# A change to a kernel

A Trainium2 kernel in raw Bass. Each change is traced through the code before it is run; then its result is given, and at the end why.

## The inputs

The reference program's inputs, by name, type and shape:

~~~text
x: float32 [8, 112, 256]
ctx_1024: float32 [8, 375, 256]
mask_1xSxS2_ik0: int32 [1, 112, 375]
mask_BxSxS2_ik1: int32 [8, 112, 375]
g_xattn: float32 [4]
g_ffn: float32 [4]
L0_xattn_qkv_w: float32 [768, 256]
L0_xattn_qkv_b: float32 [768]
L0_xattn_sa_out_w: float32 [256, 256]
L0_xattn_sa_out_b: float32 [256]
L0_xattn_in_proj_w: float32 [768, 256]
L0_xattn_in_proj_b: float32 [768]
L0_xattn_mha_out_w: float32 [256, 256]
L0_xattn_mha_out_b: float32 [256]
L0_xattn_lin1_w: float32 [1024, 256]
L0_xattn_lin1_b: float32 [1024]
L0_xattn_lin2_w: float32 [256, 1024]
L0_xattn_lin2_b: float32 [256]
L0_xattn_ln1_g: float32 [256]
L0_xattn_ln1_b: float32 [256]
L0_xattn_ln2_g: float32 [256]
L0_xattn_ln2_b: float32 [256]
L0_xattn_ln3_g: float32 [256]
L0_xattn_ln3_b: float32 [256]
L0_ffn_W_r: float32 [256, 256]
L0_ffn_W_k: float32 [256, 256]
L0_ffn_W_v: float32 [256, 256]
L0_ffn_mu_r: float32 [256]
L0_ffn_mu_k: float32 [256]
L1_xattn_Wq: float32 [256, 128]
L1_xattn_bq: float32 [128]
L1_xattn_Wk: float32 [256, 128]
L1_xattn_bk: float32 [128]
L1_xattn_Wv: float32 [256, 128]
L1_xattn_bv: float32 [128]
L1_xattn_Wo: float32 [128, 256]
L1_xattn_bo: float32 [256]
L1_ffn_gate_w: float32 [16, 256]
L1_ffn_Wg: float32 [16, 512, 256]
L1_ffn_Wu: float32 [16, 512, 256]
L1_ffn_Wd: float32 [16, 256, 512]
L1_ffn_Ws_g: float32 [512, 256]
L1_ffn_Ws_u: float32 [512, 256]
L1_ffn_Ws_d: float32 [256, 512]
L2_xattn_Wq: float32 [256, 256]
L2_xattn_bq: float32 [256]
L2_xattn_Wk: float32 [256, 256]
L2_xattn_bk: float32 [256]
L2_xattn_Wv: float32 [256, 256]
L2_xattn_bv: float32 [256]
L2_xattn_Wo: float32 [256, 256]
L2_xattn_bo: float32 [256]
L2_ffn_ln1_w: float32 [2, 256]
L2_ffn_ln1_b: float32 [2, 256]
L2_ffn_ln2_w: float32 [2, 256]
L2_ffn_ln2_b: float32 [2, 256]
L2_ffn_wq: float32 [2, 256, 256]
L2_ffn_wk: float32 [2, 256, 256]
L2_ffn_wv: float32 [2, 256, 256]
L2_ffn_wo: float32 [2, 256, 256]
L2_ffn_bq: float32 [2, 256]
L2_ffn_bk: float32 [2, 256]
L2_ffn_bv: float32 [2, 256]
L2_ffn_bo: float32 [2, 256]
L2_ffn_gate_w: float32 [2, 256, 8]
L2_ffn_gate_b: float32 [2, 8]
L2_ffn_e_w1: float32 [2, 8, 256, 1024]
L2_ffn_e_b1: float32 [2, 8, 1024]
L2_ffn_e_w2: float32 [2, 8, 1024, 256]
L2_ffn_e_b2: float32 [2, 8, 256]
L3_xattn_w_q: float32 [256, 1024]
L3_xattn_w_k: float32 [256, 1024]
L3_xattn_w_v: float32 [256, 1024]
L3_xattn_w_o: float32 [1024, 256]
L3_ffn_w_gate: float32 [1024, 256]
L3_ffn_w_up: float32 [1024, 256]
L3_ffn_w_down: float32 [256, 1024]
~~~

## The kernel

This version passes the check below. Parts that the changes do not touch are left out, as marked.

~~~python
from contextlib import ExitStack
import numpy as np
import concourse.bass as bass
from concourse import mybir
F32 = mybir.dt.float32
BF16 = mybir.dt.bfloat16
I32 = mybir.dt.int32
U32 = mybir.dt.uint32
ALU = mybir.AluOpType
ACT = mybir.ActivationFunctionType
AX_X = mybir.AxisListType.X
B, T, C = 8, 112, 256
S2 = 375
P = 128
KC = C // P
LANES = 4
ITERS = B // LANES
TOP2 = 2
PAIRS = B * TOP2
SEQ_ITEMS = LANES * TOP2
# ... lines 21 to 26 left out
E2, FF = 8, 1024
# ... lines 28 to 44 left out
    def at(self, it, r=0, j=0):
        return self.sem, it * (self.times * self.lanes) + (self.base + r * self.lanes + j + 1)
# ... lines 47 to 61 left out
    def __init__(self, tiles, heads, d, keys, key_tiles, wq, wk, wv, bq=None, bk=None, bv=None,
                 mask=None, guard=False, masked=None, by_parity=None, q_rows=None, turned=None):
        self.tiles, self.heads, self.d, self.keys, self.key_tiles = tiles, heads, d, keys, key_tiles
# ... lines 65 to 85 left out
def flamingo(nc, A, out):
    ctx = ExitStack()
    with ctx:
# ... lines 89 to 93 left out
        def phase(turns, one=(), lanes=LANES, **times):
            return phase_signals(known, make, turns, one, lanes, times)
        psum = ctx.enter_context(nc.psum_tensor("psum", [P, 8, 512], F32))
        bank = [psum[:, i, :] for i in range(8)]
        bank_s, bank_t = bank[0:4], bank[4:8]
        bank_bf = [b.bitcast(BF16) for b in bank]
        X = sb("x_state", [T, B, C])
# ... lines 101 to 105 left out
        cols = sb("columns", [P, sum(COLS.values()) ])
# ... lines 107 to 126 left out
        one_col = sb("one_column", [P, 1])
# ... lines 128 to 135 left out
        tok_slot = sb("token_slots", [T, PAIRS], U32)
# ... lines 137 to 147 left out
        LB = 4864
        arena = sb("arena", [P, LANES * LB])
        at = {"n": 0}
# ... lines 151 to 184 left out
        off = {}
# ... lines 186 to 239 left out
        tinies = [tiny, three(arena[0:T, off["w"] + 1024:off["w"] + 1024 + 20 * LANES], 20)]
# ... lines 241 to 244 left out
        gate_rows = [[arena[0:E2, j * LB + at_:j * LB + at_ + T] for j in range(LANES)]
                     for at_ in (off["s"], off["c"] + 520)]
        gate_rows_all = [lanes[0:E2, :, at_:at_ + T] for at_ in (off["s"], off["c"] + 520)]
        acc_pairs = [[lanes[0:T, 2 * h:2 * h + 2, off["w"] + 256 + it * C:off["w"] + 256 + (it + 1) * C]
                      for h in range(2)] for it in range(ITERS)]
        h2w = [three(arena[:, j * LB + off["c"]:j * LB + off["c"] + 2 * KC * T], 2) for j in range(LANES)]
        n = off["c"] + 72
        hrow = [three(arena[0:T, j * LB + n:j * LB + n + 2 * C], 2) for j in range(LANES)]
        n += 2 * C
        picks = arena[0:T, n:n + P].rearrange("t (g e) -> t g e", e=E2)
        picks_of = arena[0:T, n:n + P].rearrange("t (b k e) -> t b k e", k=TOP2, e=E2)
        before = arena[0:T, LB + n:LB + n + T]
        steps = arena[0:1, LB + n + T:LB + n + T + 30]
        groups_before = arena[:, 2 * LB + n:2 * LB + n + P]
        n += 3 * LB
        chunks_before = arena[0:E2, n:n + P]
        chunks_upto, whole = arena[0:E2, n + P:n + P + E2], arena[0:E2, n + P + E2:n + P + E2 + MAX_OF]
        of_expert = arena[:, n + P + 15:n + P + 15 + E2]
        assert n + P + 15 + E2 <= 3 * LB + off["w"]
        count = arena[:, 2048:2048 + T]
        place = arena[0:T, LB + 2048:LB + 2048 + P].rearrange("t (g e) -> t g e", e=E2)
        placef = arena[0:T, 2 * LB + 2048:2 * LB + 2048 + PAIRS]
        fill, used = arena[0:E2, 3 * LB + 2048:3 * LB + 2048 + MAX_OF], arena[0:E2, 3 * LB + 2060:3 * LB + 2061]
        held = arena[0:1, 3 * LB + 2100:3 * LB + 2100 + 240].rearrange("o (c e) -> o c e", e=E2)
# ... lines 269 to 275 stand in the diff
        tok_hid = [arena[:, s * LB + 2048:s * LB + 2048 + 8 * P] for s in range(2)]
        tok_x = [arena[:, (2 + s) * LB + 2048:(2 + s) * LB + 2048 + C] for s in range(2)]
        tok_xT = [three(arena[:, (2 + s) * LB + 2048 + C:(2 + s) * LB + 2048 + 2 * C], 2) for s in range(2)]
        tok_y = [arena[:, (2 + s % 2) * LB + 2048 + (2 + s // 2) * C:(2 + s % 2) * LB + 2048 + (3 + s // 2) * C]
                 for s in range(TOK_SLOTS)]
        tok_got = stream[0:T, 4096:8192].rearrange("t (i j k c) -> t i j k c", i=ITERS, j=LANES, k=TOP2)
# ... lines 282 to 287 left out
        def row(name, n=T):
# ... lines 289 to 291 left out
        NORM_A, NORM_B, NORM_A2, NORM_B2 = range(4)
        def f_norms(l):
            return (0, 2, 4, 5) if l == 0 else (0, 1, 2, 3)
        def norm_counts(n, of_x=1):
            m = n - of_x
            return dict(stats_done=m, var_ready=m, veps_ready=2 * m, rstd_ready=2 * m, normed=n)
# ... lines 298 to 319 left out
        af = [Attention(2, 8, 16, T, 1, w_f[l][0], w_f[l][1], w_f[l][2], f"f{l}_bq", f"f{l}_bk",
# ... lines 321 to 324 left out
        one = ("rstd_ready", "veps_ready")
        use = {k: n * ITERS for n, k in enumerate(("l0x", "l0f", "l1x", "rt", "l2x", "f0", "l3x", "l3f"))}
# ... lines 327 to 335 left out
        two = dict(lanes=2)
        p_ex = phase(E1 // EX_SLOTS, gu_out=1, e_gelu=1, e_hid=1, e_out=1, e_kept=1, lanes=EX_SLOTS)
        p_sh = phase(B // 2, gu_out=1, e_gelu=1, e_hid=1, e_out=1, added=1, **two)
        p_l2x = phase(ITERS, one, **norm_counts(1), turned=1, xT_ready=1, proj_out=1, x_added=1,
# ... lines 340 to 351 left out
        p_m.append(phase(ITERS, lanes=1, gu_out=2 * SEQ_ITEMS, e_gelu=2 * SEQ_ITEMS,
                         e_out=SEQ_ITEMS, added=SEQ_ITEMS))
# ... lines 354 to 377 left out
        s_route, s_rmm, s_tokadd, s_scat, s_zero, s_rconst, s_tid, s_picks, s_wo0 = (make(n) for n in (
# ... lines 379 to 406 left out
        def x_norm(v, k, p, it, dst):
            wait_first(v, s_xrstd, it + (use[k] + 1))
            for j in range(LANES):
                b = it * LANES + j
                v.tensor_scalar(dst(j), x_at(it, j), x_mean[:, bass.ds(b, 1)], x_rstd[:, bass.ds(b, 1)],
                                ALU.subtract, ALU.mult).then_inc(p["normed"].sem, 1)
        def x_stats_ahead(v, k, p, it):
            x_stats(v, it + (use[k] + 1), (ITERS - 1) - it, lambda j: p["x_added"].at(it - 1, 0, j))
        def norm_stats(v, p, it, r, src, ready=None):
# ... lines 416 to 423 left out
        def norm_rstd(g, p, it, r):
            for h in range(2):
                wait_first(g, *p["var_ready"].at(it, r, 2 * h + 1))
                of = slice(2 * h, 2 * h + 2)
                g.tensor_scalar(veps[:, of], mv[:, of, 1], EPS, None, ALU.add).then_inc(p["veps_ready"].sem, 1)
                g.wait_ge(*p["veps_ready"].at(it, 2 * r + h))
                g.tensor_tensor(rstd[:, of], veps[:, of], minus_half[0:T, of], ALU.pow).then_inc(p["rstd_ready"].sem, 1)
        def norm_apply(v, p, it, r, src, dst):
            for j in range(LANES):
                if j % 2 == 0:
                    v.wait_ge(*p["rstd_ready"].at(it, 2 * r + j // 2))
                v.tensor_scalar(dst(j), src(j), mv[:, j, 0:1], rstd[:, j:j + 1], ALU.subtract,
                                ALU.mult).then_inc(p["normed"].sem, 1)
# ... lines 437 to 439 left out
        def turn(pe, p, it, r, rn, src, idle=0, free=None):
            keep_busy(pe, bank_t[3], idle)
            for j in range(LANES):
                if free is not None and free(j) is not None:
                    pe.wait_ge(*free(j))
                pe.wait_ge(*p["normed"].at(it, rn, j))
# ... lines 446 to 449 left out
        def keep_turned(act, p, it, r):
            for j in range(LANES):
                act.wait_ge(*p["turned"].at(it, r, j))
                act.copy(xT[j], three(bank_t[j][:, 0:2 * T], 2)).then_inc(p["xT_ready"].sem, 1)
# ... lines 454 to 480 left out
        def keys_ahead(pe, a, p, it, js, keys_ready, keys_out):
            for j in js:
                pe.wait_ge(*keys_ready(it, j))
# ... lines 484 to 487 left out
        def keep_keys_ahead(act, a, p, it, js, keys_out):
            for j in js:
                act.wait_ge(*keys_out.at(0, j))
                if a.bk is None:
                    last = act.copy(kT[j][:, 0:a.keys], keys_bank(j)[:, 0:a.keys])
                else:
# ... lines 494 to 500 stand in the diff
                    if free is not None:
                        pe.wait_ge(*free(j))
                    pe.wait_ge(*p["xT_ready"].at(it, rx, j))
                    if keys_ready is not None:
                        pe.wait_ge(*keys_ready(it, j))
                else:
                    pe.wait_ge(*p["rowmin_ready"].at(it, m * a.steps - 1, j))
                k = keys_of(j)
                if m or j >= ahead:
                    matmuls(pe, bank_s[j][:, 0:a.keys], [(a.wk[:, c, f], k[:, c, :]) for c in range(KC)])
                matmuls(pe, bank_s[j][:, Q_AT:Q_AT + T], [(a.wq[:, c, f], xT[j][:, c, :]) for c in range(KC)])\
                    .then_inc(p["kq_out"].sem, 1)
            def values_of(m, j):
# ... lines 514 to 516 left out
                k = keys_of(j)
# ... lines 518 to 522 left out
            def scores_of(r):
                m, s = r // a.steps, r % a.steps
                for j in range(LANES):
                    rows = a.rows(s, j)
                    if s == 0:
                        pe.wait_ge(*p["q_ready"].at(it, m, j))
                        if m == 0 and j < ahead:
                            pe.wait_ge(*p["k_ready"].at(it, 0, j))
                    else:
                        pe.wait_ge(*p["rowmin_ready"].at(it, r - 1, j))
                    if a.whole_pairs:
                        lhs, rhs = qT[j][rows, 0, :], split[j][rows, :, :]
# ... lines 535 to 540 stand in the diff
                m, s = r // a.steps, r % a.steps
                if s:
                    pe.wait_ge(*p["probs_T"].at(it, r - 1))
                    pe.wait_ge(*p["probs_rest_T"].at(it, r - 1))
# ... lines 545 to 588 left out
            for m in range(a.tiles):
                for s in range(a.steps):
# ... lines 591 to 609 left out
                    if not more and onto is not None:
                        for j in range(2):
                            pe.wait_ge(*p["rowmin_ready"].at(it, r, j))
                            onto(j)
                    if not more and last_step is not None:
                        pe.wait_ge(*p["rowmin_ready"].at(it, r, LANES - 1))
                        last_step()
# ... lines 617 to 622 left out
                    if not more and onto is not None:
                        for j in range(2, LANES):
                            pe.wait_ge(*p["rowmin_ready"].at(it, r, j))
                            onto(j)
# ... lines 627 to 633 stand in the diff
                    v.wait_ge(*p["kq_out"].at(it, m, j))
                    for e in range(2):
                        v.tensor_scalar(split[j][:, e, :], bank_s[j][:, 0:T], col(a.bk, m), parity[:, e:e + 1],
                                        ALU.add, ALU.mult)
                elif m == 0 and j < ahead:
# ... lines 639 to 641 left out
                if b is None:
# ... lines 643 to 649 left out
            def keep_v(m, j):
# ... lines 651 to 653 left out
                if a.bv is None:
                    last = v.tensor_copy(vd, vs)
                else:
                    bv = a.bv[0:a.key_w, m * P:(m + 1) * P].unsqueeze(1).broadcast_to([a.key_w, a.key_tiles, P])
                    last = v.tensor_tensor(vd, vs, bv, ALU.add)
                last.then_inc(p["v_ready"].sem, 1)
            def mask_and_min(r):
                if r >= 2:
# ... lines 662 to 667 stand in the diff
                            out=a.masked(r, j)[0:T, ks], in0=bank_s[j][0:T, ks], in1=a.mask(j), scale=1.0,
                            scalar=3.0e38, op0=ALU.add, op1=ALU.min, accum_out=rowmin[:, j, n:n + 1])
                    last.then_inc(p["rowmin_ready"].sem, 1)
            def keep_rest(r):
# ... lines 672 to 674 left out
                if a.whole_pairs:
                    if r % a.steps + 1 < a.steps and (between is None or r not in between):
# ... lines 677 to 730 left out
        def attend_scalar(act, a, p, it, ahead=0, own=()):
# ... lines 732 to 762 left out
            def keep_sums(m):
                act.wait_ge(*p["rinv_out"].at(it, m))
                act.copy(inv_all, three(turned_inv[:, 0:LANES * T], LANES)).then_inc(p["rinv_T"].sem, 1)
# ... lines 766 to 787 left out
        def attend_gpsimd(g, a, p, it, between=None):
            for m in range(a.tiles):
                if a.paired:
                    for j in range(LANES):
                        g.wait_ge(*p["v_ready"].at(it, m, j))
                        n = a.key_tiles
                        g.tensor_tensor(a.by_parity[j][0:a.key_w, :, 0:n * P].rearrange("s e (k f) -> s e k f", k=n),
                                        V[j][0:a.key_w, 0:n, :].unsqueeze(1).broadcast_to([a.key_w, 2, n, P]),
                                        parity_row[0:a.key_w, :, :].unsqueeze(2).broadcast_to([a.key_w, 2, n, P]),
                                        ALU.mult).then_inc(p["v_split"].sem, 1)
                if between is not None and m in between:
                    between[m]()
                wait_first(g, *p["rinv_ready"].at(it, 2 * m + 1 if a.guard else m))
                for j in range(LANES):
                    last = g.tensor_copy(three(spread[j], a.heads),
                                         rinv[:, j, 0:a.heads].unsqueeze(2).broadcast_to([T, a.heads, a.d]))
                last.then_inc(p["rinv_spread"].sem, 1)
# ... lines 805 to 811 left out
        def project_out(pe, p, it, r, w, ready, onto=False, stop=True, lanes_of=range(LANES), to=bank_s):
# ... lines 813 to 821 left out
        def add_gated(v, p, it, src, gate, ready):
            for j in range(LANES):
                v.wait_ge(*ready(j))
                v.scalar_tensor_tensor(x_at(it, j), src(j), gates[0:T, gate:gate + 1], x_at(it, j), ALU.mult,
                                       ALU.add).then_inc(p["x_added"].sem, 1)
# ... lines 827 to 872 left out
        def _(sp):
# ... lines 874 to 877 left out
            def context(which, it, j, before=None):
                if before is not None:
                    sp.wait_ge(*before)
# ... lines 881 to 949 left out
            for it in range(ITERS):
                for j in range(LANES):
                    if it:
                        context("l2", it, j, p_l2x["v_out"].at(0, a2.tiles - 1, j))
                        sp.wait_ge(*p_l2x["rowmin_ready"].at(0, a2.tiles * a2.steps - 1, j))
# ... lines 955 to 1008 left out
            for it in range(ITERS):
                for j in range(LANES):
                    sp.wait_ge(*p_l3f["x_added"].at(it, 0, j))
# ... lines 1012 to 1015 left out
        def _(g):
            g.memset(minus_half[:, :], -0.5).then_inc(s_half, 1)
            g.memset(one_col[:, :], 1.0).then_inc(s_half, 1)
# ... lines 1019 to 1032 left out
            for it in range(ITERS):
# ... lines 1034 to 1045 left out
                for j in range(LANES):
                    g.wait_ge(*p["normed"].at(it, 2, j))
# ... lines 1048 to 1051 left out
                norm_rstd(g, p, it, 2)
# ... lines 1053 to 1057 left out
            def rstds_twice(group):
                of, n = slice(group * LANES, (group + 1) * LANES), 4 + 5 * group
                a, b = tiny[:, 15, :], tiny[:, 18, :]
                g.wait_ge(s_xrstd, use["f0"] + group + 1)
                g.tensor_tensor(a, x_rstd[:, of], x_rstd[:, of], ALU.mult).then_inc(s_half, 1)
# ... lines 1063 to 1069 left out
                g.tensor_tensor(tiny[:, 16 + group, :], b, x_rstd[:, of], ALU.mult).then_inc(s_half, 1)
            p = p_l2x
            x_rstds(g, use["l2x"] + 1, 1)
            attend_gpsimd(g, a2, p, 0)
            x_rstds(g, use["l2x"] + 2, 0)
            rstds_twice(0)
            attend_gpsimd(g, a2, p, 1)
# ... lines 1077 to 1094 stand in the diff
            def rows_at(it, r):
                return g.value_load(tok_base[0:1, bass.ds(it * TOK_SLOTS + r, 1)], min_val=0, max_val=SPARE * P)
            def chunk_rows(at_, r):
# ... lines 1098 to 1119 left out
            def gather(i):
                for j in range(LANES):
                    for k in range(TOP2):
                        n = (i * LANES + j) * TOP2 + k
# ... lines 1124 to 1126 left out
            def gather_rest():
                for j in range(LANES):
                    g.wait_ge(s_yg[j], TOP2 * 16)
# ... lines 1130 to 1153 left out
        def _(act):
# ... lines 1155 to 1157 left out
            act.copy(sv_T, three(bank[1], 4)).then_inc(s_folded, 1)
            keep_turned(act, p_l0x, 0, 0)
            act.wait_ge(s_fold, 2)
            act.copy(w_sv, three(bank[2], 2)).then_inc(s_folded, 1)
            act.wait_ge(s_fold, 3)
            act.copy(rows[0:T, 0, :], bank[3][0:T, 0:C]).then_inc(s_folded, 1)
            for it in range(ITERS):
# ... lines 1165 to 1168 left out
                else:
                    act.wait_ge(s_fold, 4)
                    act.copy(norm0[:, :, :], three(bank[5][:, 256:256 + 4 * KC], 4)).then_inc(s_folded, 1)
# ... lines 1172 to 1182 left out
            for it in range(ITERS):
# ... lines 1184 to 1192 left out
                for j in range(LANES):
# ... lines 1194 to 1196 left out
                    act.activation(sig_rows[j], bank_s[j][0:T, 0:C], ACT.Sigmoid).then_inc(p["sig"].sem, 1)
# ... lines 1198 to 1203 left out
            for it in range(ITERS):
                for j in range(LANES):
                    act.wait_ge(*p["turned"].at(it, 0, j))
                    act.copy(rxT[j], three(bank_t[j][:, 0:2 * T], 2)).then_inc(p["xT_ready"].sem, 1)
                for j in range(LANES):
                    b = it * LANES + j
                    act.copy(xnT_all[:, :, b, :], three(bank_t[j][:, 0:2 * T], 2)).then_inc(p["xT_spread"].sem, 1)
# ... lines 1211 to 1215 left out
            act.copy(scoreT, bank[0][:, 0:T]).then_inc(s_ract, 1)
# ... lines 1217 to 1222 left out
            with act.Fori(0, E1 // EX_SLOTS) as i:
                for n in range(EX_SLOTS + 1):
# ... lines 1225 to 1234 left out
                    act.copy(eo[:, i * EX_SLOTS + s, :], bank[s % 2 * 3 + 2][0:T, 0:C]).then_inc(p_ex["e_kept"].sem, 1)
# ... lines 1236 to 1240 left out
            act.copy(normf[:, :, :], three(bank[7][:, 0:8 * KC], 8)).then_inc(s_folded, 1)
# ... lines 1242 to 1244 left out
            for it in range(ITERS):
                if it:
                    keep_keys_ahead(act, a2, p_l2x, it, range(2), keys_l2[0])
                keep_turned(act, p_l2x, it, 0)
                attend_scalar(act, a2, p_l2x, it, ahead=2 if it else 0)
# ... lines 1250 to 1252 left out
            def keep_gate_rows(p, l, it):
                act.wait_ge(*p["cw_turned"].at(it))
                act.copy(gate_rows_all[l], three(bank[6][0:E2, 0:LANES * T], LANES)).then_inc(p["cwT_ready"].sem, 1)
            def keep_accs(p, it):
                for h in range(2):
                    act.wait_ge(*p["b2_out"].at(it, 0, 2 * h + 1))
                    act.copy(acc_pairs[it][h], three(bank[7 - h][0:T, :], 2)).then_inc(p["acc_ready"].sem, 2)
# ... lines 1260 to 1270 left out
            for l in range(2):
                p = p_f[l]
                first2 = f_norms(l)[NORM_A2]
                for it in range(ITERS):
                    keep_turned_affine(act, p, it, 0, normf[:, 4 * l, :], normf[:, 4 * l + 1, :])
# ... lines 1276 to 1284 stand in the diff
                        keep_second(act, p, it, normf[:, 6, :], normf[:, 7, :])
                    for j in range(LANES):
                        wait_first(act, *p["normed"].at(0, first2 + it, j))
                        act.copy(accs[j][:, it, :], bank_s[j][0:T, 0:C]).then_inc(p["acc_kept"].sem, 1)
                gate_exp(p, 1)
                if l == 1:
                    for n in range(ITERS * SEQ_ITEMS):
# ... lines 1292 to 1296 left out
                act.wait_ge(s_rmm, 3)
                act.copy(count, bank[0][:, 0:T]).then_inc(s_route, 1)
# ... lines 1299 to 1345 left out
        def _(pe):
# ... lines 1347 to 1450 left out
            for it in range(ITERS):
                for j in range(LANES):
                    pe.wait_ge(*p["normed"].at(it, 0, j))
# ... lines 1454 to 1457 left out
                for j in range(LANES):
                    if it == 0:
                        pe.wait_ge(*p_l1x["x_added"].at(ITERS - 1, 0, j))
# ... lines 1461 to 1558 left out
            def pair_hidden(n):
# ... lines 1560 to 1563 left out
                for half in range(2):
                    if n >= 2:
                        pe.wait_ge(*p["e_gelu"].at(0, 2 * (n - 2) + half))
                    for m in range(4 * half, 4 * half + 4):
                        last = matmuls(pe, bank[n % 2 * 2 + half][:, m % 4 * T:(m % 4 + 1) * T],
                                       [(w1[:, c, m * P:(m + 1) * P], h2w[r // TOP2][:, it, c * T:(c + 1) * T])
# ... lines 1570 to 1580 left out
            def turn_second(it):
                p = p_f[1]
                keep_busy(pe, bank_t[3], 6)
                for j in range(LANES):
                    pe.wait_ge(*p["normed"].at(0, NORM_A2 + it, j))
# ... lines 1586 to 1588 left out
                last.then_inc(p["hmean_sum"].sem, 1)
                for j in range(LANES):
                    for c in range(KC):
# ... lines 1592 to 1604 stand in the diff
                    pe.wait_ge(s_wf1, 80)
                for it in range(ITERS):
                    turn(pe, p, it, 0, (at_norm[NORM_A + it]) - it * p["normed"].times, first[it], 0 if it else ([0, 32][l]),
                         (lambda j: p["xT_ready"].at(0, 1, 3 if j == 2 else j) if l == 1 and j < 3
# ... lines 1609 to 1623 stand in the diff
                        for j in range(LANES):
                            last = matmuls(pe, bank[7][0:T, 256 + j * E2:256 + (j + 1) * E2],
                                           [(hmean[:, 1, j, c:c + 1].broadcast_to([P, T]), w_f[1][4][:, c, :])
# ... lines 1627 to 1629 left out
                    turn(pe, p, it, 1, (at_norm[NORM_A2 + it]) - it * p["normed"].times, [h[:, it, :] for h in hrow], 6)
# ... lines 1631 to 1635 left out
                if l == 1:
                    items = ITERS * SEQ_ITEMS
# ... lines 1638 to 1646 left out
                    continue
                p = p_m[0]
                pe.wait_ge(s_picks, ITERS * TOP2)
# ... lines 1650 to 1656 stand in the diff
                pe.matmul(bank[3][0:T, E2:2 * E2], used.broadcast_to([E2, T]), ident[0:E2, 0:E2], start=True,
                          stop=True).then_inc(s_rmm, 1)
                for i in range(ITERS):
# ... lines 1660 to 1717 left out
            for it in range(ITERS):
# ... lines 1719 to 1724 left out
                attend_tensor(pe, a3, p, it, 0, lambda j: cT[j], ctx_ready("l3"), ahead=2 if it else 0,
                              last_step=(lambda: turn_quantized(0)) if it else None)
# ... lines 1727 to 1753 left out
            def down_of(it, j):
                if it == 0 or j != 1:
                    pe.wait_ge(*p["x_added"].at(it, 0, j - 1 - (it if j else 0)))
# ... lines 1757 to 1759 left out
            def projection(j):
                if j:
                    pe.wait_ge(*p["h_part"].at(0, 0, UNITS - 2 if j == 1 else UNITS - 3))
                project_out(pe, p_l3x, ITERS - 1, 0, w_o3, lambda n: p_l3x["o_T"].at(ITERS - 1, a3.tiles - 1),
                            lanes_of=(j,), to=proj3_bank)
# ... lines 1765 to 1792 left out
        def _(v):
# ... lines 1794 to 1798 left out
            v.tensor_copy(ident_bf[:, :], ident[:, :]).then_inc(p_x["x_added"].sem, LANES)
# ... lines 1800 to 1815 left out
            for it in range(ITERS):
# ... lines 1817 to 1836 left out
                def sums_of(h):
                    for j in range(2 * h, 2 * h + 2):
                        v.wait_ge(*p["proj_out"].at(it, 2, j))
                        v.wait_ge(*p["residual"].at(it, 1, j))
                        v.tensor_tensor(y[j], bank_s[j][0:T, 0:C], xa[j], ALU.add).then_inc(p["summed"].sem, 1)
# ... lines 1842 to 1846 left out
                def scaled_of(h):
                    for j in range(2 * h, 2 * h + 2):
                        v.wait_ge(*p["var_ready"].at(it, 2, j))
                        v.scalar_tensor_tensor(y[j], y[j], mv[:, j, 0:1], made[:, 0, :], ALU.subtract,
                                               ALU.mult).then_inc(p["normed"].sem, 1)
                def added_of(h):
                    v.wait_ge(*p["rstd_ready"].at(it, 4 + h))
                    for j in range(2 * h, 2 * h + 2):
                        v.wait_ge(*p["normed"].at(it, 4 if it == ITERS - 1 else 3, j))
                        v.wait_ge(*p["x_shifted"].at(it, 0, j))
                        v.scalar_tensor_tensor(x_at(it, j), y[j], rstd[:, j:j + 1], x_at(it, j), ALU.mult,
                                               ALU.add).then_inc(p["x_added"].sem, 1)
# ... lines 1859 to 1873 left out
            def gate_values(it):
                for j in range(LANES):
                    v.wait_ge(*p_l0f["proj_out"].at(it, 0, j))
                    v.wait_ge(*p_l0f["sig"].at(it, 0, j))
                    v.tensor_tensor(xa[j], sig_rows[j], bank_s[j][0:T, 0:C], ALU.mult).then_inc(p_l0f["gated"].sem, 1)
# ... lines 1879 to 1961 left out
            def norm_twice(p, it, dst, lanes_of):
                v.wait_ge(s_half, 4 + 5 * (it + 1))
                for j in lanes_of:
                    b = it * LANES + j
                    v.tensor_scalar(dst[j], X[:, b, :], x_mean[:, b:b + 1], tiny[:, 16 + it, j:j + 1], ALU.subtract,
                                    ALU.mult).then_inc(p["normed"].sem, 1)
# ... lines 1968 to 1983 left out
            def gates_first(p, l, it):
# ... lines 1985 to 2004 left out
                if l == 1:
                    v.tensor_copy(ids[:, it * LANES:(it + 1) * LANES, :], gix[:, :, 0:TOP2]).then_inc(p["ids_ready"].sem, 1)
            def gates_second(p, l, it):
                of = slice(it * LANES, (it + 1) * LANES)
                v.wait_ge(*p["g_topf"].at(it))
                for k in range(TOP2):
                    chosen_k = picks_of[:, of, k, :] if l == 0 else gsm[:, 2 + k, :, :]
                    last = v.tensor_tensor(chosen_k, iota8[:, :].unsqueeze(1).broadcast_to([T, LANES, E2]),
                                           gsm[:, 5, :, k:k + 1].broadcast_to([T, LANES, E2]), ALU.is_equal)
                    if l == 0:
                        last.then_inc(s_picks, 1)
                if l == 1:
                    last.then_inc(p["g_step"].sem, 1)
                v.wait_ge(*p["g_exp"].at(it))
                v.tensor_scalar(tiny[:, 2, :], tiny[:, 1, :], 1.0, None, ALU.add).then_inc(p["g_step"].sem, 1)
                v.wait_ge(*p["g_step"].at(it, l + 0))
                v.reciprocal(tiny[:, 3, :], tiny[:, 2, :]).then_inc(p["g_step"].sem, 1)
                v.wait_ge(*p["g_step"].at(it, l + 1))
                v.tensor_tensor(tiny[:, 4, :], tiny[:, 3, :], tiny[:, 1, :], ALU.mult).then_inc(p["g_step"].sem, 1)
                v.wait_ge(*((s_picks, it * TOP2 + TOP2) if l == 0 else p["g_step"].at(it)))
                v.wait_ge(*p["g_step"].at(it, l + 2))
                for k in range(TOP2):
                    chosen_k = picks_of[:, of, k, :] if l == 0 else gsm[:, 2 + k, :, :]
                    v.tensor_tensor(gsm[:, 2 + k, :, :], chosen_k,
                                    tiny[:, 3 + k, :].unsqueeze(2).broadcast_to([T, LANES, E2]), ALU.mult)\
                        .then_inc(p["g_step"].sem, 1)
                v.wait_ge(*p["g_step"].at(it, l + 4))
                v.tensor_tensor(gsm[:, 4 + 2 * it, :, :], gsm[:, 2, :, :], gsm[:, 3, :, :], ALU.add)\
                    .then_inc(p["g_cw"].sem, 1)
                v.tensor_copy(cw[:, of, :], tiny[:, 3:3 + TOP2, :].rearrange("t k j -> t j k"))\
                    .then_inc(p["cw_spread"].sem, LANES)
            def add_tokens(it, j):
                v.wait_ge(s_yg[j], TOP2 * (it + 1) * 16)
                for k in range(TOP2):
                    if k:
                        v.wait_ge(s_tokadd, it * SEQ_ITEMS + TOP2 * j + 1)
# ... lines 2041 to 2044 left out
            def norm_of_tokens(p, it, add=False):
                for h in range(2):
                    for j in range(2 * h, 2 * h + 2):
                        if add:
                            add_tokens(it, j)
                        v.wait_ge(s_tokadd, it * SEQ_ITEMS + TOP2 * (j + 1))
# ... lines 2051 to 2054 left out
            def norm_once(p, it, lanes_of):
                for j in lanes_of:
                    b = it * LANES + j
                    v.tensor_scalar(accs[j][:, it, :], X[:, b, :], x_mean[:, b:b + 1], x_rstd[:, b:b + 1], ALU.subtract,
                                    ALU.mult).then_inc(p["normed"].sem, 1)
            def summed_out(j):
                return bank_s[j][0:T, 0:C]
            def slots_of(i, src, products, done):
                of, half = slice(i * SEQ_ITEMS, (i + 1) * SEQ_ITEMS), P // 2
                v.wait_ge(s_rmm, products)
                v.tensor_tensor(place[:, of, :], src[0:T, 0:half].rearrange("t (g e) -> t g e", e=E2), picks[:, of, :],
                                ALU.mult).then_inc(s_route, 1)
                v.wait_ge(s_route, done + 1)
# ... lines 2068 to 2078 stand in the diff
                    for c in range(KC):
                        last = v.tensor_scalar(hmean[:, 1, :, c], three(bank[7][:, 0:LANES * KC], LANES)[:, :, c],
                                               normf[:, 6, c:c + 1],
# ... lines 2082 to 2084 left out
            def add_pair(n):
                it, r = n // SEQ_ITEMS, n % SEQ_ITEMS
                j, k = r // TOP2, r % TOP2
# ... lines 2088 to 2093 left out
            def add_l2_ffn(it):
                for j in range(LANES):
                    b = it * LANES + j
                    v.wait_ge(*p_m[1]["added"].at(0, TOP2 * b + 1))
# ... lines 2098 to 2100 left out
            for l in range(2):
                p = p_f[l]
                v.wait_ge(s_rows2, 16 if l == 0 else 32)
                lanes_of = range(LANES)
                if l == 0:
                    norm_once(p, 0, lanes_of)
                    x_stats(v, use["f0"] + 1, 1)
                    attend_vector(v, af[l], p, 0, {1: lambda: norm_twice(p, 1, y, (0, 1)), 2: lambda: norm_twice(p, 1, y, (2, 3)),
                                                   4: lambda: norm_once(p, 1, (0, 1)), 5: lambda: norm_once(p, 1, (2, 3))})
                else:
# ... lines 2111 to 2114 left out
                    norm_apply(v, p, 0, NORM_A, acc(0), lambda j: xn[j])
                    attend_vector(v, af[l], p, 0, {4: lambda: [add_tokens(1, j) for j in (0, 1)],
                                                   5: lambda: [add_tokens(1, j) for j in (2, 3)],
# ... lines 2118 to 2126 stand in the diff
                    v.wait_ge(*p["cw_spread"].at(ITERS - 1, 0, LANES - 1))
                    for it in range(ITERS):
                        v.wait_ge(*p["acc_ready"].at(it, 0, LANES - 1))
                        for r in range(SEQ_ITEMS):
                            add_pair(it * SEQ_ITEMS + r)
# ... lines 2132 to 2137 left out
                slots_of(1, bank[2], 4, 6)
                v.wait_ge(s_rmm, 5)
                v.tensor_scalar(fill, whole, bank[1][0:E2, 0:1], None, ALU.is_lt).then_inc(s_route, 1)
                v.wait_ge(s_route, 10)
                v.tensor_reduce(used, fill, AX_X, ALU.add).then_inc(s_route, 1)
                v.wait_ge(s_rmm, 6)
                n = MAX_TURNS * TOK_SLOTS
                v.tensor_tensor(held[:, 0:n, :], bank[3][0:1, 0:E2].unsqueeze(1).broadcast_to([1, n, E2]),
                                steps[:, 0:n].unsqueeze(2).broadcast_to([1, n, E2]), ALU.is_le).then_inc(s_route, 1)
                v.tensor_scalar(held[:, n:n + 1, 0:MAX_TURNS].rearrange("o c e -> o (c e)"), steps[:, n:n + MAX_TURNS],
                                bank[3][0:1, E2 - 1:E2], None, ALU.is_lt).then_inc(s_route, 1)
                v.tensor_scalar(chunks_left, bank[3][0:1, E2:2 * E2], -1.0, float(MAX_OF), ALU.mult, ALU.add)\
                    .then_inc(s_route, 1)
                v.wait_ge(s_route, 13)
                v.tensor_reduce(idf[:, 0:n], held[:, 0:n, :], AX_X, ALU.add)
                v.tensor_reduce(idf[:, n:n + 1], held[:, n, 0:MAX_TURNS], AX_X, ALU.add).then_inc(s_tid, 1)
                v.wait_ge(s_tid, 1)
                v.tensor_scalar(tok_ids[:, :], idf[:, 0:n + 1], float(E2 - 1), None, ALU.min).then_inc(s_tid, 1)
                v.wait_ge(s_route, 14)
                v.tensor_tensor(held[:, 0:n, :], held[:, 0:n, :], chunks_left.unsqueeze(1).broadcast_to([1, n, E2]),
                                ALU.mult).then_inc(s_route, 1)
                v.wait_ge(s_route, 15)
                v.tensor_reduce(basef[:, 0:n], held[:, 0:n, :], AX_X, ALU.add).then_inc(s_route, 1)
                v.wait_ge(s_route, 16)
                v.tensor_tensor(basef[:, 0:n], basef[:, 0:n], steps[:, 0:n], ALU.add).then_inc(s_route, 1)
                v.wait_ge(s_route, 17)
# ... lines 2164 to 2166 left out
                v.tensor_scalar(past_use, basef[:, 0:n], float(SPARE), None, ALU.is_ge).then_inc(s_route, 1)
                v.wait_ge(s_route, 18)
                v.tensor_tensor(basef[:, 0:n], basef[:, 0:n], past_use, ALU.add).then_inc(s_route, 1)
                v.wait_ge(s_route, 19)
# ... lines 2171 to 2208 left out
            def largest_x(it):
                for j in range(LANES):
                    v.wait_ge(*p_l3f["normed"].at(it, 0, j))
# ... lines 2212 to 2282 left out
            def add_ffn(it, j):
                v.wait_ge(*p_l3f["proj_out"].at(it, 0, j))
                v.scalar_tensor_tensor(x_at(it, j), down_banks[it][j % 2][0:T, 0:C], tinies[it][:, 13, j:j + 1], x_at(it, j), ALU.mult,
                                       ALU.add).then_inc(p_l3f["x_added"].sem, 1)
            v.wait_ge(s_gadd, B)
            for it in range(ITERS):
# ... lines 2289 to 2292 left out
                if it:
                    attend_vector(v, a3, p, it, {4: lambda: normalize_x(0), 6: lambda: largest_x(0), 8: lambda: scale_x(0),
                                                 10: lambda: round_x(0), 12: lambda: quantize_x(0)}, ahead=2,
                                  last_step=lambda: keep_quantized(0))
# ... lines 2297 to 2300 left out
            lanes_of = range(LANES)
            def add_attended(j):
                v.wait_ge(*p_l3x["proj_out"].at(ITERS - 1, 0, j))
                v.scalar_tensor_tensor(x_at(1, j), proj3_bank[j][0:T, 0:C], gates[0:T, 3:4], x_at(1, j), ALU.mult,
                                       ALU.add).then_inc(p_l3x["x_added"].sem, 1)
                wait_first(v, *p_l3x["x_added"].at(ITERS - 1, 0, j))
# ... lines 2307 to 2357 left out
    columns = lambda v: v.reshape(-1, P).T
# ... lines 2359 to 2368 left out
    same = expert[:, None] == expert[None, :]
# ... lines 2370 to 2432 left out
~~~

## The check

Each version is built for the chip and then run in the instruction-level simulator with its race detector on. The run must end, and the outputs must be finite and agree with the reference within bounds. A version can fail by a data race, a semaphore race, a deadlock, NaN or inf, wrong values, a read of memory that it has not written, or a refusal by the build. The simulator fills memory that was never written with NaN and refuses most reads of bytes that still belong to an earlier tile. The race detector takes semaphore waits and drains, with what follows from them, as order. Queue order serves between TensorE's matmuls and transposes, except in the row-tile case below; on another engine it does not order a compute instruction's write after an earlier compute instruction's read, whatever the distance. It also counts as data races, when nothing orders them, two engines on one PSUM bank and 32-partition quadrant, reads included; two matmuls from different row tiles of one tiling mode into one bank and quadrant; and two Pool instructions in which different Q7 cores both read or both write the same 16 partitions, the cores being counted from each operand's start partition. A wait on an engine's compute instruction covers its earlier compute instructions. Most reads of SBUF or PSUM bytes last written under another tensor's name are refused, padding included.

## Change 1, to the kernel above

~~~diff
--- before.py
+++ after.py
@@ -269,7 +269,11 @@
         idf = arena[0:1, 3 * LB + 2400:3 * LB + 2430]
         tok_put = arena[0:1, LB + off["w"] + 1024:LB + off["w"] + 1024 + MAX_TURNS * TOK_SLOTS].bitcast(I32)
         past_use = arena[0:1, LB + off["w"] + 1050:LB + off["w"] + 1050 + MAX_TURNS * TOK_SLOTS]
-        whole_of = arena[0:E2, 3 * LB + 2062:3 * LB + 2063]
+        n = 2 * LB + off["w"] + 1024
+        place_first, placef_first = arena[0:T, n:n + P // 2], arena[0:T, n + P // 2:n + P // 2 + SEQ_ITEMS]
+        n += P // 2 + SEQ_ITEMS
+        count_first, whole_of = arena[0:P // 2, n:n + 1], arena[0:E2, n + 1:n + 2]
+        assert n + 2 <= 3 * LB
         chunks_left = arena[0:1, 3 * LB + 2064:3 * LB + 2064 + E2]
         basef = arena[0:1, 3 * LB + 2432:3 * LB + 2462]
         SPARE = E2 * MAX_OF
@@ -494,7 +498,8 @@
                     last = act.activation(kT[j][:, 0:a.keys], keys_bank(j)[:, 0:a.keys], ACT.Identity,
                                           bias=col(a.bk, 0))
                 last.then_inc(p["k_ready"].sem, 1)
-        def attend_tensor(pe, a, p, it, rx, keys_of, keys_ready, onto=None, free=None, ahead=0, last_step=None):
+        def attend_tensor(pe, a, p, it, rx, keys_of, keys_ready, onto=None, free=None, ahead=0, last_step=None,
+                          beside=None):
             def keys_queries(m, j):
                 f = slice(m * P, (m + 1) * P)
                 if m == 0:
@@ -535,6 +540,8 @@
                     else:
                         lhs = split[j][rows, a.odd(s, 0), :] if a.paired else qT[j][rows, 0, :]
                         rhs = kT[j][rows, 0:a.keys]
+                    if j == 0 and beside is not None and r in beside:
+                        beside[r]()
                     pe.matmul(bank_s[j][0:T, 0:a.group * a.keys], lhs, rhs, start=True, stop=True)\
                         .then_inc(p["scores"].sem, 1)
             def turn_probs(r):
@@ -627,7 +634,7 @@
                     if more:
                         values_of(m + 1, 2)
                         values_of(m + 1, 3)
-        def attend_vector(v, a, p, it, between=None, ahead=0, last_step=None):
+        def attend_vector(v, a, p, it, between=None, ahead=0, last_step=None, beside=None):
             def keep_q(m, j):
                 ps, b = bank_s[j][:, Q_AT:Q_AT + T], None if a.bq is None else col(a.bq, m)
                 if a.whole_pairs:
@@ -662,6 +669,8 @@
                     wait_first(v, *p["probs_turned"].at(it, r - 2))
                 for j in range(LANES):
                     wait_first(v, *p["scores"].at(it, r, j))
+                    if j == 0 and beside is not None and r in beside:
+                        beside[r]()
                     for i in range(a.group):
                         ks, n = slice(i * a.keys, (i + 1) * a.keys), r % 2 * 2 + i
                         last = nc.vector.tensor_tensor_reduce(
@@ -1077,18 +1086,24 @@
             x_rstds(g, use["f0"] + 1, 1)
             rstds_twice(1)
             p = p_f[0]
-            for it in range(ITERS):
-                attend_gpsimd(g, af[0], p, it)
-                norm_rstd(g, p, 0, it)
-            g.wait_ge(s_zero, 16)
-            for i in range(ITERS):
-                g.wait_ge(s_route, 5 if i == 0 else 9)
-                g.wait_ge(*p["normed"].at(0, f_norms(0)[NORM_A2 + i], LANES - 1))
-                for j in range(LANES):
+            def scatter(i, lanes_of):
+                for j in lanes_of:
                     for k in range(TOP2):
                         n = (i * LANES + j) * TOP2 + k
                         g.indirect_dma_start(tok_rows, bass.IndirectOffsetOnAxis(ap=tok_slot[:, n:n + 1], axis=0),
                                              hrow[j][:, i, :], None).then_inc(s_scat, 16)
+            attend_gpsimd(g, af[0], p, 0)
+            norm_rstd(g, p, 0, 0)
+            attend_gpsimd(g, af[0], p, 1)
+            g.wait_ge(s_zero, 16)
+            g.wait_ge(s_route, 5)
+            g.wait_ge(*p["normed"].at(0, f_norms(0)[NORM_A2], LANES - 1))
+            scatter(0, (0, 1))
+            norm_rstd(g, p, 0, 1)
+            scatter(0, (2, 3))
+            g.wait_ge(s_route, 9)
+            g.wait_ge(*p["normed"].at(0, f_norms(0)[NORM_B2], LANES - 1))
+            scatter(1, range(LANES))
             g.wait_ge(s_tid, 4)
             turns = g.value_load(tok_ids[0:1, MAX_TURNS * TOK_SLOTS:MAX_TURNS * TOK_SLOTS + 1], min_val=MIN_TURNS,
                                  max_val=MAX_TURNS)
@@ -1276,9 +1291,6 @@
                     if it:
                         gate_exp(p, it - 1)
                     attend_scalar(act, af[l], p, it, own=(1,) if it else ((1, 2, 4, 5), (4, 5, 6))[l])
-                    if l == 0 and it:
-                        act.wait_ge(s_rmm, 1)
-                        act.copy(count[0:P // 2, :], bank[4][0:P // 2, 0:T]).then_inc(s_route, 1)
                     if l == 0:
                         keep_turned_affine(act, p, it, 1, normf[:, 2, :], normf[:, 3, :])
                     else:
@@ -1592,13 +1604,21 @@
                         last = pe.transpose(turned_second(j, c), xn[j][:, c * P:(c + 1) * P], ident[0:T, 0:T])
                     last.then_inc(p["turned"].sem, 1)
             picked = picks.rearrange("t g e -> t (g e)")
-            def slots_of(i, to):
+            def slots_of(i, to, held):
                 of = slice(i * P // 2, (i + 1) * P // 2)
                 held_by = slice(0, (i + 1) * P // 2)
-                pe.matmul(to[0:T, 0:P // 2], before, picked[:, of], start=True, stop=False)
-                pe.matmul(to[0:T, 0:P // 2], count[held_by, :], groups_before[held_by, of], start=False, stop=False)
-                pe.matmul(to[0:T, 0:P // 2], whole_of.broadcast_to([E2, T]), chunks_before[:, of], start=False,
+                pe.matmul(to, before, picked[:, of], start=True, stop=False)
+                pe.matmul(to, held, groups_before[held_by, of], start=False, stop=False)
+                pe.matmul(to, whole_of.broadcast_to([E2, T]), chunks_before[:, of], start=False,
                           stop=True).then_inc(s_rmm, 1)
+            def count_of_first():
+                pe.wait_ge(s_picks, TOP2)
+                pe.matmul(bank_s[0][0:P // 2, 256:257], picked[:, 0:P // 2], one_col[0:T, 0:1], start=True, stop=True)\
+                    .then_inc(s_rmm, 1)
+            def slots_of_first():
+                pe.wait_ge(s_rconst, 16 * 7)
+                pe.wait_ge(s_route, 2)
+                slots_of(0, bank_s[0][0:T, 256:256 + P // 2], count_first.broadcast_to([P // 2, T]))
             for l in range(2):
                 p, first, at_norm = p_f[l], (xn, y), f_norms(l)
                 if l == 1:
@@ -1609,15 +1629,9 @@
                           else p["g_val"].at(0, 0, j)) if it else None)
                     attend_tensor(pe, af[l], p, it, 0, lambda j: xT[j], None,
                                   lambda j: add_on(pe, j, row2(l, "bo"), more=accs[j][:, it, :]),
-                                  None if it or l else lambda j: p_l2x["x_added"].at(ITERS - 1, 0, j))
+                                  None if it or l else lambda j: p_l2x["x_added"].at(ITERS - 1, 0, j),
+                                  beside={5: count_of_first, 6: slots_of_first} if l == 0 and it else None)
                     project_out(pe, p, it, 0, w_f[l][3], lambda j: p["o_T"].at(it, af[l].tiles - 1), onto=True)
-                    if l == 0 and it:
-                        pe.wait_ge(s_picks, TOP2)
-                        pe.matmul(bank[4][0:P // 2, 0:T], picked[:, 0:P // 2], one_col[0:T, 0:1].broadcast_to([T, T]),
-                                  start=True, stop=True).then_inc(s_rmm, 1)
-                        pe.wait_ge(s_rconst, 16 * 7)
-                        pe.wait_ge(s_route, 2)
-                        slots_of(0, bank[5])
                     if l == 1:
                         turn_second(it)
                         pe.wait_ge(*p["hmean_ready"].at(it))
@@ -1650,7 +1664,7 @@
                 pe.matmul(bank[0][:, 0:T], picked, one_col[0:T, 0:1].broadcast_to([T, T]), start=True,
                           stop=True).then_inc(s_rmm, 1)
                 pe.wait_ge(s_route, 6)
-                slots_of(1, bank[2])
+                slots_of(1, bank[2][0:T, 0:P // 2], count)
                 pe.matmul(bank[1][0:E2, 0:T], of_expert, count, start=True, stop=True).then_inc(s_rmm, 1)
                 pe.wait_ge(s_route, 11)
                 pe.matmul(bank[3][0:T, 0:E2], used.broadcast_to([E2, T]), chunks_upto, start=True, stop=True)
@@ -2068,11 +2082,23 @@
                 v.tensor_reduce(placef[:, of], place[:, of, :], AX_X, ALU.add).then_inc(s_route, 1)
                 v.wait_ge(s_route, done + 2)
                 v.tensor_copy(tok_slot[:, of], placef[:, of]).then_inc(s_route, 1)
+            def keep_count_of_first():
+                v.wait_ge(s_rmm, 1)
+                v.tensor_copy(count_first, bank_s[0][0:P // 2, 256:257]).then_inc(s_route, 1)
+            def pick_slots_of_first():
+                v.wait_ge(s_rmm, 2)
+                v.tensor_tensor(place_first.rearrange("t (g e) -> t g e", e=E2),
+                                bank_s[0][0:T, 256:256 + P // 2].rearrange("t (g e) -> t g e", e=E2),
+                                picks[:, 0:SEQ_ITEMS, :], ALU.mult).then_inc(s_route, 1)
+            def keep_slots_of_first():
+                v.wait_ge(s_route, 3)
+                v.tensor_reduce(placef_first, place_first.rearrange("t (g e) -> t g e", e=E2), AX_X, ALU.add)\
+                    .then_inc(s_route, 1)
+                v.wait_ge(s_route, 4)
+                v.tensor_copy(tok_slot[:, 0:SEQ_ITEMS], placef_first).then_inc(s_route, 1)
             def second_norm(p, l, it, dst):
                 n = it if l == 0 else NORM_A2 + it
                 norm_stats(v, p, 0, n, summed_out, lambda j: p["proj_out"].at(it, 0, j))
-                if l == 0 and it:
-                    slots_of(0, bank[5], 2, 2)
                 norm_apply(v, p, 0, n, summed_out, dst)
                 if l == 1:
                     v.wait_ge(*p["hmean_sum"].at(it))
@@ -2118,9 +2144,12 @@
                                                    6: lambda: norm_of_tokens(p, 1)})
                     norm_apply(v, p, 0, NORM_B, acc(1), lambda j: y[j])
                 second_norm(p, l, 0, (lambda j: hrow[j][:, 0, :]) if l == 0 else (lambda j: xn[j]))
-                attend_vector(v, af[l], p, 1, {1: lambda: gates_second(p, l, 0)})
                 if l == 0:
                     v.memset(whole_of, float(MAX_OF)).then_inc(s_route, 1)
+                    attend_vector(v, af[l], p, 1, {1: lambda: gates_second(p, l, 0), 5: keep_slots_of_first},
+                                  beside={5: keep_count_of_first, 6: pick_slots_of_first})
+                else:
+                    attend_vector(v, af[l], p, 1, {1: lambda: gates_second(p, l, 0)})
                 second_norm(p, l, 1, (lambda j: hrow[j][:, 1, :]) if l == 0 else (lambda j: xn[j]))
                 gates_second(p, l, 1)
                 if l == 1:
~~~

### Trace

1. The diff, hunk by hunk.
   - Arena names: `whole_of` moves from `3 * LB + 2062` to lane 2. New `place_first` (64 columns), `placef_first` (8) and `count_first` (1) sit beside it from `2 * LB + off["w"] + 1024`.
   - `attend_tensor`: a `beside` hook runs before the lane 0 score matmul into `bank_s[0]`.
   - `attend_vector` and `mask_and_min`: a `beside` hook runs after the lane 0 scores wait.
   - Pool: scatter 0 is split around `norm_rstd(g, p, 0, 1)`; waits on `s_zero`, `s_route` 5 and `normed` move ahead of that norm.
   - ACT: the `count[0:P // 2, :]` copy from bank 4 goes, with its wait `s_rmm` 1.
   - PE helpers: `slots_of` takes output and `held`; `count_of_first` and `slots_of_first` write bank 0 columns 256 and up.
   - PE loop: hooks at r = 5 and 6 when l = 0, it = 1; the bank 4 and bank 5 block goes.
   - PE second half: `slots_of(1, bank[2][0:T, 0:P // 2], count)`.
   - DVE: three helpers replace `slots_of(0, bank[5], 2, 2)`, and the `whole_of` memset comes earlier.

2. Space. The new names take 64 + 8 + 1 + 1 = 74 columns, guarded by `assert n + 2 <= 3 * LB`. `acc_pairs` ends at `off["w"] + 768` in lane 2, below 1024. `tinies` uses lane 0 at 1024 and `tok_put` lane 1. Everything is under the one name `arena`, so no foreign-name read arises among these. Other lane 2 tenants at this offset are left out.

3. Are the `s_route` values still unique? The memset gives 1, `keep_count_of_first` 2, `pick_slots_of_first` 3, the reduce 4 and the `tok_slot` copy 5. All are DVE increments in queue order, replacing the old mix with ACT. Pool waits for 5. ACT's whole-count copy then gives 6 after `s_rmm` 3, and `slots_of(1, bank[2], 4, 6)` gives 7, 8, 9. On `s_rmm`, count gives 1, slots 2, the full count 3, slots 1 gives 4. All match their waits.

4. Who writes the new operands first? `picks` for group 0 comes from `gates_second(p, l, 0)` at `between` 1, and PE waits `s_picks` 2. `count_first` is written by the DVE copy, and PE waits `s_route` 2, which covers the earlier memset of `whole_of` as well. The constants are covered by `s_rconst` 112. `place_first` and `placef_first` are each read after waits 3 and 4. Shapes: the count is K = 112, M = 64, N = 1. The slots use K = 112, 64 and 8, M = 112, N = 64. The broadcast `count_first` gives a [64, 112] stationary operand, which fits.

5. Can the queues lock? At r = 5 PE needs only `s_picks` 2, due at DVE `between` 1. DVE then waits `s_rmm` 1, issued ahead of scores 5. At r = 6 PE needs `s_route` 2, which DVE gave before `rowmin_ready` (5, 0). `keep_slots_of_first` at `between` 5 waits for 3, which comes from `mask_and_min(6)`; this holds if `mask_and_min(r + 1)` precedes `between[r]`. That loop is left out, so no fault is drawn from it.

6. Pool: does moving `norm_rstd(…, 1)` behind `s_route` 5 form a cycle? Value 5 needs only DVE work inside attention 1, before `second_norm(p, l, 1, …)` waits for that rstd. The rstd wait is therefore downstream. The first `normed` group is older still. Scatter 1 still waits for 9 and for the last norm. No cycle follows.

7. Do DVE and PE meet on bank 0? At r = 5 PE issues the count and then score 5 of lane 0. DVE waits for `scores` (5, 0), copies the count and later finishes `rowmin_ready` (5, 0). PE's next lane 0 access waits for that value at s ≠ 0, before the hook. At r = 6 DVE reads columns 256 to 319 after `s_rmm` 2 and scores (6, 0); PE's score 7 waits for rowmin (6, 0). The two engines are separated by these pairs. Columns 0:224 of scores, for 112 keys and a group of two, do not overlap 256:320. A later `start=True` clears bits, not data, as the Trainium skill's PSUM page states, and the slots group has ended.

8. Do PE's own writes meet in bank 0? At r = 6 the queue holds K = 112, then K = 64, then `whole_of.broadcast_to([E2, T])` with K = 8 from partition 0, M = 112. Directly behind it comes `pe.matmul(bank_s[j][0:T, 0:a.group * a.keys], lhs, rhs, …)` for lane 0. Its operands are `[rows, …]` with `rows = a.rows(s, j)`, slices that vary with the step. With d = 16 and heads in pairs, a slice is 32 partitions. The tile has 128 partitions, so four steps make r = 6 step s = 2, rows 64:96 for lane 0 if steps follow partitions.

9. Row tiles then: K = 8 at partition 0 occupies the 32-row tile at 0, and the score matmul the 32-row tile at 64. Both have M = 112, so they share one tiling mode, and both write partitions 0 to 111 of bank 0. The Trainium skill's PSUM page says that two TensorE writes from different row tiles of one mode into one bank and quadrant collide, disjoint columns being no help since the bank is the unit. Is there a wait between them? The score matmul's own wait, on `rowmin_ready` (5, 0), stands before the hook, the waits inside the hook stand ahead of its products, and `s_rmm` 2 is awaited by DVE, not by PE. Nothing orders the pair.

10. Does the r = 5 hook have the same trouble? Count has K = 112, the full-row mode, against a 32-row score matmul: another mode, so that clause does not name it. The old block wrote banks 4 and 5, with no score matmul directly behind in the same bank, so this adjacency is new.

11. Weighing. Counts, operands, Pool order and PE-to-DVE handovers close. The unordered pair is the K = 8 `whole_of` matmul and score 6 of lane 0 in bank 0, present on every schedule if `a.rows(2, 0)` is not rows 0:32; the body of `rows` is left out. The forecast is a data race on a PSUM bank between row tiles, with the unseen `between` order a lesser risk.

Verdict before the run: it fails with a data race (chance of passing: 35 in 100).

### Result

The version failed with a data race.

~~~text
PsumBankConflict: PSUM bank conflict (core 0): PE WRITE(psum) and the earlier PE WRITE(psum) both use PSUM bank 0, partitions 0-31, and nothing orders them: the earlier instruction is PE instruction #3382 and engine PE is only synchronized with PE instructions through #3368. PSUM collision: two Tensor Engine matmuls from different row tiles (stationary operands at SBUF partitions 0 and 64, tiling mode 32x128) write the same PSUM bank quadrant (partitions 0-111 and 0-111) without ordering. The PE array runs different row tiles of one tiling mode concurrently; on trn2 this is NRT error 1004 (PSUM_COLLISION) at 4 or more fp32 columns per matmul and silently wrong sums at 1-2 columns.
Prior Instruction I-8840 :  PE Matmult out=[dt.float32@psum_set+256:[[4096, 112], [1, 64]]] in=[dt.float32@arena_set+18176:[[19456, 8], [1, 64]], dt.float32@arena_set+14575:[[19456, 8], [0, 112]]] start_tensor_calc=False stop_tensor_calc=True tile_size=(32, 128) tile_position=(0, 0)  update:S[routing_products]++1
Current Instruction I-8841 :  PE Matmult out=[dt.float32@psum_set:[[4096, 112], [1, 224]]] in=[dt.float32@arena_set+1245184:[[19456, 32], [1, 224]], dt.float32@arena_set+1246176:[[19456, 32], [1, 112]]] start_tensor_calc=True stop_tensor_calc=True tile_size=(32, 128) tile_position=(64, 0)  update:S[scores]++1
~~~

## Trying a fix

Step 9 found this fault: I-8840 is the `whole_of` matmul at tile position (0, 0), I-8841 the r = 6 lane 0 score matmul at (64, 0), both in bank 0 under tile size (32, 128). A PE wait on `s_rmm` 2 must stand between them.

~~~diff
--- before.py
+++ after.py
@@ -1620,4 +1620,5 @@
                 pe.wait_ge(s_route, 2)
                 slots_of(0, bank_s[0][0:T, 256:256 + P // 2], count_first.broadcast_to([P // 2, T]))
+                pe.wait_ge(s_rmm, 2)
             for l in range(2):
                 p, first, at_norm = p_f[l], (xn, y), f_norms(l)
~~~

The K = 8 matmul itself raises `s_rmm` to 2, so the new wait holds score 6 until that write has ended. PE has already issued the increment, and value 3 comes later in PE's queue, so neither a lock nor a semaphore race follows. Score 7 is behind `rowmin_ready` (6, 0). The remaining risk is what the first fault hid: `keep_slots_of_first` at `between` 5 needs `mask_and_min(6)` first, and that order is left out. Chance of passing: 82 in 100.

The patched version deadlocked.

~~~text
DeadlockException: Deadlock detected!
simulate(): machine quiescent with 5 timeline(s) still parked — deadlock:
  Core 0: PE waits for ACT, ACT waits for PE.
  The program has branches, so an instruction said to be still to come may never run.
  Core 0: PE is stuck at I-8893 (EventSemaphore, just before kernel.py:560): probs_T (Sem129) is 63 and must be >= 64. ACT I-3186 (TensorCopy, kernel.py:766) would add 1, but comes 1 instruction after I-3185, where ACT is stuck; 49 more instructions would add to it.
  Core 0: ACT is stuck at I-3185 (EventSemaphore, just before kernel.py:766): probs_turned (Sem128) is 64 and must be >= 66. PE I-8904 (Matmult, kernel.py:560) would add 1, but comes 8 instructions after I-8893, where PE is stuck; 49 more instructions would add to it.
[cut]
~~~

### A second try, on top of the first

The first fault is gone; another that it hid now shows. With f0's two turns, 8 steps each, ending at 66, `probs_T` 64 belongs to r = 5 of turn 1 and `probs_turned` 66 to r = 7. PE lacks copy 5 before it can turn 6; ACT is already at 7, the last step. At `it` = 0 `own` matches the `between` keys, (1, 2, 4, 5) and (4, 5, 6), and at `it` = 1 it was (1,) for key 1. `keep_rest` tests `r not in between`, so DVE likely leaves those copies to ACT. The change added key 5 for l = 0 without adding 5 to `own`, so neither engine makes that copy. A repair that keeps key 5 can give step 5 to ACT, for l = 0 only; l = 1 has no such key.

~~~diff
--- before.py
+++ after.py
@@ -1291,5 +1291,5 @@
                     if it:
                         gate_exp(p, it - 1)
-                    attend_scalar(act, af[l], p, it, own=(1,) if it else ((1, 2, 4, 5), (4, 5, 6))[l])
+                    attend_scalar(act, af[l], p, it, own=((1, 5), (1,))[l] if it else ((1, 2, 4, 5), (4, 5, 6))[l])
                     if l == 0:
                         keep_turned_affine(act, p, it, 1, normf[:, 2, :], normf[:, 3, :])
~~~

ACT then makes copy 5 and raises `probs_T` to 64, PE turns 6, and `own` again equals the `between` keys for both layers. Turn 0 of f0 already lets ACT own step 5, so the path is in use. PE likely passed score 7 before its stop, which suggests `mask_and_min(6)` ran ahead of the hook at 5. What remains is a later hidden fault in slots, Pool order or left-out arena tenants. Chance of passing: 84 in 100.

The patched version passed the check.

The pass confirms both hunks together: the wait closes the bank 0 pair, and with 5 in `own` the queues run to the end. That the copy of step 5 was missing fits the pass, but the body of `keep_rest` under its printed condition, the loop of `attend_scalar` and the bases behind "8 steps each, ending at 66" are left out, so that count was a guess. The patch cures both faults. It was not run on a chip.

## Why change 1 failed

For the race, the deciding rule is in the message and in the Trainium skill's PSUM page: different row tiles of one tiling mode may not write one bank and quadrant at once, and queue order does not serve there. Before the change the slots products went to `bank[5]`, outside `bank_s = bank[0:4]`, where the scores go. A chip would be harmed: at 64 and 224 columns the skill page and the message give error 1004. This was not run on a chip.

The second fault is a deadlock. A step named in `between` on DVE likely leaves its copy of the turned probabilities to ACT, which, apart from the last step of each tile, likely makes it only for steps in `own`. In that reading the two sets have to agree for each layer and turn. Before the change they did: key 1 alone stood against `own=(1,)`. The added key 5 broke the pair, and `((1, 5), (1,))[l]` restores it.

The trace in hindsight. The forecast of a data race was right, and by the real cause. Steps 8 and 9 decided it. Step 8 inferred the rows from the left-out body of `a.rows`; the message confirms 64, which settles the doubt in step 11.

Step 6 is false in "needs only DVE work inside attention 1": `s_route` 5 also needs PE's two products, through `v.wait_ge(s_rmm, 1)` and `v.wait_ge(s_rmm, 2)`. Neither product waits for the moved norm, so its conclusion stands.

Step 5 looked for a lock in the `s_route` and `s_rmm` waits and left out that a new `between` key needs its match in ACT's `own`; the deadlock of the first try lay there. Its open condition is settled by the patched version: `keep_slots_of_first` stays at `between` 5 and waits for the 3 that `mask_and_min(6)` brings, and the run ended, so `mask_and_min(6)` comes first.

To carry over. When a matmul is moved into a PSUM bank beside matmuls on row slices, compare the stationary operands' start partitions and tiling modes. If the row tiles differ within one mode and share a bank and quadrant, look for a wait by PE between them that follows from the first one's completion, directly or through another engine, even where the columns are disjoint. When a hook is added at a new step on one engine, look for a list on another engine that has to name the same step.
